# Two-layer hyperbolic graph network: attention aggregation, then weighted neighbour sums

A Trainium2 kernel in Tile, and a series of changes to it. Each change is traced through the code, then its result is given.

The kernel walks the destination nodes in four strips of 128-column blocks and, within a strip, the 26 source blocks j from 25 down to 0, grouped into rounds whose tiles are 1024 columns wide. Each round turns an adjacency tile into a mask, accumulates neighbour counts in the PSUM tile `pc` (kept as `behind(j)` rows), and multiplies sigmoid and distance terms into sums in `po`. A finished strip is handed to a generator, `post`, whose portions `advance` issues between later work and which ends by writing `s2` for the strip's blocks. Layer one takes each `behind(j)` row as power-of-two weights (rows 12 to 15 are stored decoded), accumulates `s2` times those weights in seven PSUM tiles, and applies the last weight matrix and the bias. Tile orders reads and writes in the order in which they are traced, layer one keeps PE, DVE and Activation in written order, and a range test in `flag` sends unusual inputs to a general path.

## The inputs

The reference program's inputs, by name, type and shape:

~~~text
x: float32 [3327, 64]
adj: float32 [3327, 3327]
L0_gnn_r: float32 [1]
L0_gnn_w_att: float32 [128, 1]
L0_gnn_b_att: float32 [1]
L1_gnn_weight: float32 [64, 64]
L1_gnn_bias: float32 [64]
~~~

## The kernel

This version passes the check below. Parts that the changes do not touch are left out, as marked.

~~~python
import math
from contextlib import ExitStack
import numpy as np
import concourse.bass as bass
import concourse.tile as tile
from concourse import mybir
from concourse.masks import make_identity
from concourse._compat import with_exitstack
F32 = mybir.dt.float32
F16 = mybir.dt.float16
BF16 = mybir.dt.bfloat16
I32 = mybir.dt.int32
U16 = mybir.dt.uint16
U8 = mybir.dt.uint8
AF = mybir.ActivationFunctionType
ALU = mybir.AluOpType
AX = mybir.AxisListType
PSUM = bass.MemoryType.PSUM
P = 128
N = 3327
NB = 26
NP = NB * P
D = 64
K = D + 2
STRIPS = [(0, 8), (8, 8), (16, 6), (22, 4)]
FMAX = 8 * P
JD = range(12, 16)
IN_ORDER = {mybir.EngineType.PE, mybir.EngineType.DVE, mybir.EngineType.Activation}
AHEAD, LOADS = 1, 4
EARLY = 3
SGB, ADB = 5, 5
ON_ACT = ((1, 2), (5, 8), (3, 4), (1, 2))
PORTIONS, LAST = (2, 4, 4, 8), 8
BIG, LATER, ACT = 4, 99, 100
ROUND = (3.5, 3.5, 2.8, 1.9)
LEAD = 4
GSTRIPS = [(0, 7), (7, 7), (14, 6), (20, 6)]
GFMAX = 7 * P
MIN_NORM = 1e-15
EPS_BALL = 0.004
EPS_LN = 1e-5
SMAX = 1.0 - 2.0**-23
S0 = 1.0 / 16
Q1 = math.sqrt(0.2)
Q0 = Q1 * 5.0 / 6.0
QK = 1.0 - 0.2 * 25.0 / 36.0
E_MIN = 2.0**-36
D_MIN = 2.0**-27
MAX_NEIGH = 100
LN2 = math.log(2.0)
OFF = 512.0
QMAX = 0.14
ZS = 64.0
QS = ZS * ZS / 2
WB = 936.0 / QS
WG = 4.885261340725196
WH = -0.0959413860521814
WA = 4.016768702491527
WD = 1.3535842460438006 / WA
KB = D + 7
HS = 1024.0
def halves(n):
    return [(a, min(a + 512, n)) for a in range(0, n, 512)]
def general(ctx, tc, x, adj_t, r, w_att, b_att, weight, bias, out):
    nc = tc.nc
    V, A = nc.vector, nc.scalar
    const = ctx.enter_context(tc.tile_pool(name="const", bufs=1))
    ident = const.tile([P, P], F32, name="ident")
    make_identity(nc, ident)
    upper = const.tile([P, P], BF16, name="upper")
    ones = const.tile([P, P], BF16, name="ones")
# ... lines 72 to 76 left out
    def column(value, name):
        t = const.tile([P, 1], F32, name=name)
        nc.gpsimd.memset(t, value)
        return t
    one_c = column(1.0, "one_c")
    q0_c = column(Q0, "q0_c")
    cnt_c = column(255.0 - OFF, "cnt_c")
    exp_c = column(-255.0 * LN2, "exp_c")
    def across(src, n, name):
        t = const.tile([P, n], F32, name=name)
        nc.sync.dma_start(t, bass.AP(tensor=src.tensor, offset=src.offset, ap=[[0, P], [1, n]]))
        return t
    x_sb = const.tile([P, NB, D], F32, name="x_sb")
    nc.sync.dma_start(x_sb, x.rearrange("(t p) d -> p t d", p=P))
    r_c = across(r, 1, "r_c")
    watt = across(w_att, 2 * D, "watt")
    batt = across(b_att, 1, "batt")
    bias_b = across(bias, D, "bias_b")
    w_sb = const.tile([D, D], F32, name="w_sb")
    nc.sync.dma_start(w_sb, weight)
    inv_r = const.tile([P, 1], F32, name="inv_r")
    V.reciprocal(inv_r, r_c)
    c_c = const.tile([P, 1], F32, name="c_c")
    V.tensor_mul(c_c, inv_r, inv_r)
    sqc = const.tile([P, 1], F32, name="sqc")
    V.scalar_tensor_tensor(sqc, inv_r, -1.0, inv_r, op0=ALU.mult, op1=ALU.max)
    absr = const.tile([P, 1], F32, name="absr")
    V.scalar_tensor_tensor(absr, r_c, -1.0, r_c, op0=ALU.mult, op1=ALU.max)
    maxnorm = const.tile([P, 1], F32, name="maxnorm")
    V.tensor_scalar(maxnorm, absr, 1.0 - EPS_BALL, None, op0=ALU.mult)
    c2_c = const.tile([P, 1], F32, name="c2_c")
    V.tensor_mul(c2_c, c_c, c_c)
    m2c = const.tile([P, 1], F32, name="m2c")
    V.tensor_scalar(m2c, c_c, -2.0, None, op0=ALU.mult)
    negc = const.tile([P, 1], F32, name="negc")
    V.tensor_scalar(negc, c_c, -1.0, None, op0=ALU.mult)
    def stat(name):
        return const.tile([P, NB], F32, name=name)
    def wide(t):
        return t[:, :, None].to_broadcast([P, NB, D])
    def rsqrt(pool, y, v):
        t = pool.tile([P, NB], F32, name="rs_t")
        A.activation(t, v, AF.Sqrt)
        V.reciprocal(y, t)
        V.tensor_mul(t, y, y)
        V.tensor_mul(t, t, v)
        V.tensor_scalar(t, t, -0.5, 1.5, op0=ALU.mult, op1=ALU.add)
        V.tensor_mul(y, y, t)
    def dot(pool, acc, a, b):
        t = pool.tile([P, NB, D], F32, name="dot_t")
        V.tensor_mul(t, a, b)
        V.tensor_reduce(acc, t, AX.X, ALU.add)
    def norm_relu(pool, dst, src):
        m = pool.tile([P, NB], F32, name="ln_m")
        y = pool.tile([P, NB], F32, name="ln_y")
        V.tensor_reduce(m, src, AX.X, ALU.add)
        V.tensor_scalar(m, m, 1.0 / D, None, op0=ALU.mult)
        V.tensor_sub(dst, src, wide(m))
        dot(pool, m, dst, dst)
        V.tensor_scalar(m, m, 1.0 / D, EPS_LN, op0=ALU.mult, op1=ALU.add)
        rsqrt(pool, y, m)
        V.tensor_mul(dst, dst, wide(y))
        V.tensor_scalar(dst, dst, 0.0, None, op0=ALU.max)
    def artanh2(s, a, b, z, n):
        V.tensor_scalar(b[:, :n], s, -2.0 * S0, -2.0 * SMAX, op0=ALU.min, op1=ALU.max)
        V.memset(b[:, n : n + 1], -2.0 * S0)
        V.tensor_scalar(s, s, -2.0 * S0, None, op0=ALU.max)
        A.activation(a[:, : n + 1], b[:, : n + 1], AF.Ln, bias=one_c, scale=-0.5)
        A.activation(b[:, : n + 1], b[:, : n + 1], AF.Ln, bias=one_c, scale=0.5)
        A.activation(z, s, AF.Square, scale=-0.5)
        A.activation(z, z, AF.Square, bias=q0_c, scale=Q1)
        V.scalar_tensor_tensor(z, z, QK, s, op0=ALU.add, op1=ALU.mult)
        V.scalar_tensor_tensor(a[:, :n], a[:, :n], a[:, n : n + 1], b[:, :n],
                               op0=ALU.subtract, op1=ALU.subtract)
        V.scalar_tensor_tensor(a[:, :n], a[:, :n], b[:, n : n + 1], z, op0=ALU.add, op1=ALU.subtract)
    h = const.tile([P, NB, D], F32, name="h")
# ... lines 153 to 158 left out
    hl_t = const.tile([K, NB, P], F32, name="hl_t")
    hw = const.tile([P, NB, D + 1], F32, name="hw")
    agg = const.tile([P, NB, D + 1], F32, name="agg")
    behind = const.tile([P, NB, NP], U8, name="behind")
    with tc.tile_pool(name="pre", bufs=1) as pre, tc.tile_pool(name="pre_ps", bufs=2, space=PSUM) as pre_ps:
# ... lines 164 to 169 left out
        x2c = pre.tile([P, NB], F32, name="x2c")
        V.tensor_scalar(x2c, x2, MIN_NORM, None, op0=ALU.max)
        y = pre.tile([P, NB], F32, name="y")
        rsqrt(pre, y, x2c)
        s = pre.tile([P, NB], F32, name="s")
        V.tensor_mul(s, x2c, y)
        V.tensor_scalar(s, s, sqc, -2.0, op0=ALU.mult, op1=ALU.mult)
        g = pre.tile([P, NB + 1], F32, name="g")
        g2 = pre.tile([P, NB + 1], F32, name="g2")
        g3 = pre.tile([P, NB], F32, name="g3")
# ... lines 180 to 187 left out
        hl = pre.tile([P, NB, K], F32, name="hl")
# ... lines 189 to 193 left out
        for b0 in range(0, NB, 4):
            nb = min(4, NB - b0)
            pt = pre_ps.tile([P, 4, P], F32, name="pt")
# ... lines 197 to 199 left out
    with tc.tile_pool(name="strip", bufs=1) as strip, tc.tile_pool(name="work", bufs=2) as work, \
            tc.tile_pool(name="ps", bufs=1, space=PSUM) as ps:
        for b0, nb in GSTRIPS:
            F = nb * P
            i0 = b0 * P
            blocks = slice(b0, b0 + nb)
            def wide_n(t):
                return t[:, blocks, None].to_broadcast([P, nb, D])
            fe = strip.tile([P, 7, K], F32, name="fe")
            fd = strip.tile([P, 7, K], F32, name="fd")
# ... lines 210 to 216 left out
            re = strip.tile([K, GFMAX], F32, name="re")
            rd = strip.tile([K, GFMAX], F32, name="rd")
            left_b = strip.tile([P, GFMAX], F32, name="left_b")
            pe = ps.tile([P, GFMAX], F32, name="pe")
            pd = ps.tile([P, GFMAX], F32, name="pd")
            pl = ps.tile([P, GFMAX], F32, name="pc")
# ... lines 223 to 230 left out
            later = strip.tile([P, GFMAX], BF16, name="later")
            po = ps.tile([P, GFMAX], F32, name="po")
            sig = {}
            for j in range(NB - 1, -1, -1):
                first, last = j == NB - 1, j == 0
                ad = work.tile([P, GFMAX], F32, name="ad", bufs=3)
                nc.sync.dma_start(ad[:, :F], adj_t[j * P : (j + 1) * P, i0 : i0 + F])
                mask = work.tile([P, GFMAX], BF16, name="mask")
                V.tensor_scalar(mask[:, :F], ad[:, :F], 0.0, None, op0=ALU.not_equal)
                pc = ps.tile([P, GFMAX], F32, name="pc")
# ... lines 241 to 249 left out
                if j % 2 == 1:
                    for jj in (j, j - 1):
                        sig[jj] = work.tile([P, GFMAX], F32, name="sg", bufs=3)
# ... lines 253 to 255 left out
                pe = ps.tile([P, GFMAX], F32, name="pe")
                pd = ps.tile([P, GFMAX], F32, name="pd")
# ... lines 258 to 260 left out
                e = work.tile([P, GFMAX], F32, name="e")[:, :F]
                d1 = work.tile([P, GFMAX + 1], F32, name="d")
# ... lines 263 to 266 left out
                y = work.tile([P, GFMAX], F32, name="y")[:, :F]
                a1 = work.tile([P, GFMAX + 1], F32, name="a")
# ... lines 269 to 275 left out
                z = work.tile([P, GFMAX], F32, name="z")[:, :F]
# ... lines 277 to 281 left out
            ot = strip.tile([D + 1, GFMAX], F32, name="ot")
            V.tensor_copy(ot[:, :F], po[: D + 1, :F])
            pa = ps.tile([P, GFMAX], F32, name="pe")
# ... lines 285 to 288 left out
    late = ctx.enter_context(tc.tile_pool(name="late", bufs=1))
    s3 = late.tile([P, NB, 3, D], BF16, name="s3")
    with tc.tile_pool(name="post", bufs=1) as post, tc.tile_pool(name="post_ps", bufs=2, space=PSUM) as post_ps:
        def small(name):
            return post.tile([P, NB], F32, name=name)
        v = agg[:, :, :D]
        sa, t0, t1, k, y2 = small("sa"), small("t0"), small("t1"), small("k"), small("y2")
        u = post.tile([P, NB, D], F32, name="u")
        w = post.tile([P, NB, D], F32, name="w")
# ... lines 298 to 335 left out
        for b in range(NB):
            pt = post_ps.tile([D, P], F32, name="pt")
            nc.tensor.transpose(pt, h[:, b, :], ident)
            ht = post.tile([D, P], F32, name="ht", bufs=2)
            A.copy(ht, pt)
            pw = post_ps.tile([P, D], F32, name="pw")
# ... lines 342 to 349 left out
    with tc.tile_pool(name="l1", bufs=2) as l1, tc.tile_pool(name="l1_ps", bufs=4, space=PSUM) as l1_ps:
        for b in range(NB):
            cols = slice(b * P, (b + 1) * P)
            ex = l1.tile([P, NB, P], BF16, name="ex")
            A.activation(ex, behind[:, :, cols], AF.Exp, bias=exp_c, scale=LN2)
            wt = l1.tile([P, NB, P], BF16, name="wt")
            V.scalar_tensor_tensor(wt, behind[:, :, cols], 255.5 - MAX_NEIGH, ex, op0=ALU.is_gt, op1=ALU.mult)
            po = l1_ps.tile([P, 3, D], F32, name="po")
            for j in range(NB):
                nc.tensor.matmul(po, wt[:, j, :], s3[:, j], start=(j == 0), stop=(j == NB - 1))
            o = l1.tile([P, D], F32, name="o", bufs=4)
# ... lines 361 to 364 left out
def fast(ctx, tc, x, adj_t, r, w_att, b_att, weight, bias, out, flag):
    nc = tc.nc
    V, A, G, T = nc.vector, nc.scalar, nc.gpsimd, nc.tensor
    const = ctx.enter_context(tc.tile_pool(name="f_const", bufs=1))
    x_sb = const.tile([P, NB, D], F32, name="x_sb")
# ... lines 370 to 373 left out
    def across(src, n, name):
        t = const.tile([P, n], F32, name=name)
        nc.gpsimd.dma_start(t, bass.AP(tensor=src.tensor, offset=src.offset, ap=[[0, P], [1, n]]))
        return t
    r_c = across(r, 1, "r_c")
    batt = across(b_att, 1, "batt")
    w_lr = const.tile([P, 2], F32, name="w_lr")
    w2 = const.tile([P, D], F32, name="w2")
    w2s = const.tile([P, D], F32, name="w2s")
    for half in (slice(0, D), slice(D, P)):
        nc.gpsimd.dma_start(w_lr[half], bass.AP(tensor=w_att.tensor, offset=w_att.offset, ap=[[1, D], [D, 2]]))
    def column(value, name):
        t = const.tile([P, 1], F32, name=name)
        G.memset(t, value)
        return t
    one_c = column(1.0, "one_c")
    q0_c = column(Q0, "q0_c")
    nhalf = const.tile([P, 8], F32, name="nhalf")
    G.memset(nhalf, -0.5)
    minus1 = const.tile([P, 8], F32, name="minus1")
    G.memset(minus1, -1.0)
    ident = const.tile([P, P], F32, name="ident")
    make_identity(nc, ident)
    id16 = const.tile([P, P], F16, name="id16")
    G.tensor_copy(id16, ident)
    cb = const.tile([P, P], BF16, name="cb")
    ca = const.tile([P, P], BF16, name="ca")
# ... lines 401 to 406 left out
    node = const.tile([P, NB], F32, name="node")
# ... lines 408 to 410 left out
    def scalar_col(name):
        return const.tile([P, 1], F32, name=name)
# ... lines 413 to 415 left out
    def guess(E, t, y, v):
        E.tensor_scalar(t.bitcast(I32), v.bitcast(I32), 1, None, op0=ALU.logical_shift_right)
        E.tensor_scalar(y.bitcast(I32), t.bitcast(I32), -1.0, float(0x5F3759DF), op0=ALU.mult, op1=ALU.add)
    def newton(E, t, y, v, steps):
        for _ in range(steps):
            E.tensor_mul(t, y, y)
            yield
            E.scalar_tensor_tensor(t, v, -0.5, t, op0=ALU.mult, op1=ALU.mult)
            yield
            E.scalar_tensor_tensor(y, t, 1.5, y, op0=ALU.add, op1=ALU.mult)
            yield
    def wide(t, n):
        return t[:, :, None].to_broadcast([P, n, D])
    x2, bal, balm, nrm, left, right, sv, su, sk, ih = (
        const.tile([P, NB], F32, name=n)
        for n in ("x2", "bal", "balm", "nrm", "left", "right", "sv", "su", "sk", "ih"))
    hw = const.tile([P, NB, D + 1], F32, name="hw")
    jz = const.tile([P, NB, P], F16, name="jz")
    ju = const.tile([P, NB, P], F16, name="ju")
    behind_hi = const.tile([P, NB - JD.stop, NP], U8, name="behind_hi")
    weight_of = const.tile([P, len(JD), NP], U16, name="weight_of")
    s2 = const.tile([P, NB, 2, D], F16, name="s2")
    left_d = tc.dram_tile([NP], F32, name="left_d")
    left_t = const.tile([NB, P], F32, name="left_t")
    post_pool = ctx.enter_context(tc.tile_pool(name="post", bufs=1))
    st = const.tile([P, 4], F32, name="st")
    behind_of = {}
    def behind(j):
        if j in JD:
            return weight_of[:, j - JD.start]
        return behind_of["lo"][:, j] if j < JD.start else behind_hi[:, j - JD.stop]
# ... lines 447 to 450 left out
    R = len(rounds)
    class Strip:
        pass
    strips = [Strip() for _ in STRIPS]
    for S, (b0, nb) in zip(strips, STRIPS):
        S.F, S.i0, S.hv, S.first = nb * P, b0 * P, halves(nb * P), True
    ad_of, mask_of, sg_of, pq_of = {}, {}, {}, {}
    def strip_in(k):
        S = strips[k]
        b0, nb = STRIPS[k]
        blocks = slice(b0, b0 + nb)
        iz = strip.tile([P, 8, P], F16, name="iz")[:, :nb]
        iu = strip.tile([KB, 8, P], F16, name="iu")[:, :nb]
        S.iz, S.iu = iz.rearrange("p b q -> p (b q)"), iu.rearrange("p b q -> p (b q)")
        if k > 0:
            nc.sync.dma_start(iz[:D], jz[D:, blocks])
            nc.sync.dma_start(iz[D:], jz[:D, blocks])
            nc.sync.dma_start(iu[:D], ju[:D, blocks])
            nc.sync.dma_start(iu[D:], ju[KB : KB + 7, blocks])
        S.left = strip.tile([P, FMAX], F32, name="left_b")
        if k > 0:
            nc.sync.dma_start(S.left[:, : S.F], bass.AP(tensor=left_d.tensor, offset=left_d.offset + S.i0,
                                                         ap=[[0, P], [1, S.F]]))
        return iz, iu
    def first_left():
        pl = ps.tile([P, FMAX], F32, name="po")
        for b in range(STRIPS[0][1]):
            T.transpose(pl[:, b * P : (b + 1) * P], left[:, b : b + 1].to_broadcast([P, P]), ident)
        return pl
    def left_to_dram(plt):
        T.transpose(plt[:NB, :], left, ident)
        V.tensor_copy(left_t, plt[:NB, :])
        nc.sync.dma_start(left_d.rearrange("(b p) -> b p", p=P), left_t)
    def part(n, t, j, a=0, b=None):
        k, lo, hi = rounds[n]
        F = strips[k].F
        return t[:, (j - lo) * F + a : (j - lo) * F + (F if b is None else b)]
    def span(n):
        k, lo, hi = rounds[n]
        return (hi - lo) * strips[k].F
    def js(n):
        k, lo, hi = rounds[n]
        return range(hi - 1, lo - 1, -1)
    def load(n):
        k, lo, hi = rounds[n]
        S = strips[k]
        ad_of[n] = ad = work.tile([P, FMAX], F32, name="ad", bufs=ADB)
        nc.sync.dma_start(ad[:, : span(n)].rearrange("p (b f) -> p b f", f=S.F),
                          adj_t[lo * P : hi * P, S.i0 : S.i0 + S.F].rearrange("(b p) f -> p b f", p=P))
    def edges(n):
        mask_of[n] = mask = work.tile([P, FMAX], BF16, name="mask", bufs=3)
        args = mask[:, : span(n)], ad_of[n][:, : span(n)]
        V.tensor_scalar(*args, 0.0, None, op0=ALU.not_equal)
    def count(n, j):
        k, lo, hi = rounds[n]
        S = strips[k]
        if S.first:
            S.pc = ps.tile([P, FMAX], F32, name="pc")
        now = part(n, mask_of[n], j)
        for f0, f1 in S.hv:
            if not S.first:
                T.matmul(S.pc[:, f0:f1], ca, S.before[:, f0:f1], start=False, stop=True, skip_group_check=True)
            T.matmul(S.pc[:, f0:f1], cb, now[:, f0:f1], start=S.first, stop=True, skip_group_check=True)
        S.before, S.first = now, False
    def read(n, j, on_act=None):
        k, lo, hi = rounds[n]
        S = strips[k]
        kept = behind(j)[:, S.i0 : S.i0 + S.F]
        num, den = ON_ACT[k]
        i = NB - 1 - j
        if on_act or (on_act is None and i * num // den != (i + 1) * num // den):
            A.activation(kept, S.pc[:, : S.F], AF.Relu, scale=128.0 if j in JD else 1.0)
        elif j in JD:
            V.tensor_scalar(kept, S.pc[:, : S.F], 0.0, 128.0, op0=ALU.max, op1=ALU.mult)
        else:
            V.tensor_scalar(kept, S.pc[:, : S.F], 0.0, None, op0=ALU.max)
    def sigmoids(n):
        S = strips[rounds[n][0]]
        sg_of[n] = sg = work.tile([P, FMAX], F32, name="sg", bufs=SGB)
        for j in js(n):
            A.activation(part(n, sg, j), S.left[:, : S.F], AF.Tanh, bias=right[:, j : j + 1], scale=0.5)
    def pair_one(n):
        w = span(n)
        sg = sg_of[n][:, :w]
        V.scalar_tensor_tensor(sg, sg, 1.0, ad_of.pop(n)[:, :w], op0=ALU.add, op1=ALU.mult)
    def pair_two(n):
        w = span(n)
        sg = sg_of[n][:, :w]
        V.scalar_tensor_tensor(sg, pq_of.pop(n)[:, :w], WD, sg, op0=ALU.add, op1=ALU.mult)
    def products(n):
        S = strips[rounds[n][0]]
        pq_of[n] = pq = ps.tile([P, FMAX], F32, name="pq", bufs=2)
        for j in js(n):
            for f0, f1 in S.hv:
                T.matmul(part(n, pq, j, f0, f1), ju[:KB, j, :], S.iu[:, f0:f1], start=True, stop=False)
                T.matmul(part(n, pq, j, f0, f1), jz[:, j, :], S.iz[:, f0:f1], start=False, stop=True)
    def total(n):
        k, lo, hi = rounds[n]
        S = strips[k]
        if hi == NB:
            S.po = ps.tile([P, FMAX], F32, name="po")
        for j in js(n):
            for f0, f1 in S.hv:
                T.matmul(S.po[: D + 1, f0:f1], hw[:, j, :], part(n, sg_of[n], j, f0, f1),
                         start=j == NB - 1, stop=j == 0)
    sums, pairs = ctx.enter_context(ExitStack()), ctx.enter_context(ExitStack())
    ps = sums.enter_context(tc.tile_pool(name="ps", bufs=1, space=PSUM))
    strip = pairs.enter_context(tc.tile_pool(name="strip", bufs=2))
    work = pairs.enter_context(tc.tile_pool(name="work", bufs=2))
# ... lines 560 to 564 left out
    pre = ahead.enter_context(tc.tile_pool(name="pre", bufs=1, side="right"))
    def small(name):
        return pre.tile([P, NB], F32, name=name)
    def between(*chains):
        chains = list(chains)
        while chains:
            chains = [c for c in chains if next(c, c) is not c]
    d, rl, sq, sr = (pre.tile([P, NB, D], F32, name=n) for n in ("d", "rl", "sq", "sr"))
    m, rs = (small(n) for n in ("m", "rs"))
    v2, y2, t2 = (pre.tile([P, 2, NB], F32, name=n) for n in ("v2", "y2", "t2"))
    v, y = v2[:, 0], y2[:, 0]
    for hs in node_halves:
        n = hs.stop - hs.start
        V.tensor_reduce(m[:, hs], x_sb[:, hs], AX.X, ALU.add)
        V.scalar_tensor_tensor(d[:, hs], wide(m[:, hs], n), -1.0 / D, x_sb[:, hs], op0=ALU.mult, op1=ALU.add)
        A.activation(sq[:, hs], d[:, hs], AF.Square)
        A.activation(rl[:, hs], d[:, hs], AF.Relu)
        A.activation(sr[:, hs], rl[:, hs], AF.Square)
    for hs in node_halves:
        V.tensor_reduce(v[:, hs], sq[:, hs], AX.X, ALU.add)
        V.tensor_reduce(rs[:, hs], sr[:, hs], AX.X, ALU.add)
    load_table = pre.tile([P, 1], F32, name="load_table")
    A.activation(load_table, one_c, AF.Ln)
    w_h = const.tile([P, 2, 2], F16, name="w_h")
# ... lines 589 to 605 left out
    def pair(t):
        return t.rearrange("p c b -> p (c b)")
# ... lines 608 to 611 left out
    zf = pre.tile([P, NB, D], F32, name="sq")
    nz = pre.tile([P, NB, 2, D], F16, name="d")
    nu = pre.tile([P, NB, KB + 7], F16, name="nu")
    nzi = pre.tile([P, 8, 2, D], F16, name="nzi")
    nui = pre.tile([P, 8, KB], F16, name="nui")
    ms, as_, yz, babs, x2c, yr, yv, s, g3 = (
        small(n) for n in ("ms", "as_", "yz", "babs", "x2c", "yr", "yv", "s", "g3"))
    g = pre.tile([P, NB + 1], F32, name="g")
    g2 = pre.tile([P, NB + 1], F32, name="g2")
# ... lines 621 to 638 left out
    def features(bs):
        V.tensor_mul(zf[:, bs], rl[:, bs], wide(yz[:, bs], bs.stop - bs.start))
    def turned_to(pt, bs, at):
        nzf = nz.rearrange("p b c d -> p b (c d)")
        n = bs.stop - bs.start
        for t, src, rows in ((0, nu, KB + 7), (n, nzf, P)):
            for b in range(n):
                T.transpose(pt[:rows, at + t + b, :], src[:, bs.start + b, :], id16)
    def kept(pt, bs, at):
        n = bs.stop - bs.start
        V.tensor_copy(ju[: KB + 7, bs], pt[: KB + 7, at : at + n, :])
        A.copy(jz[:, bs], pt[:, at + n : at + 2 * n, :])
# ... lines 651 to 678 left out
    pt = ps.tile([P, 16, P], F16, name="pq", bufs=2)
    for b in range(8):
        T.transpose(pt[:KB, b, :], nui[:, b, :], id16)
    pz = ps.tile([P, 16, P], F16, name="pq", bufs=2)
# ... lines 683 to 692 left out
    p3 = ps.tile([P, 16, P], F16, name="pq", bufs=2)
# ... lines 694 to 705 left out
    def gelus(n):
        pq = pq_of[n][:, : span(n)]
        A.activation(pq, pq, AF.Gelu, scale=-WG / QS)
        A.activation(pq, pq, AF.Gelu, scale=WH)
    def logits(bs, plr=None):
        if plr is None:
            plr = ps.tile([P, NB, 2], F32, name="po")
        for p in bs:
            for b in range(p.start, p.stop):
                z = iz[:, b, :] if p is first_i else jz[:, b, :]
                for part in (0, 1):
                    T.matmul(plr[:, b, :], z, w_h[:, part], start=part == 0, stop=part == 1)
        for p in bs:
            V.tensor_mul(left[:, p], plr[:, p, 0], yr[:, p])
            V.tensor_mul(right[:, p], plr[:, p, 1], yr[:, p])
            V.tensor_scalar(right[:, p], right[:, p], batt, 0.5, op0=ALU.add, op1=ALU.mult)
# ... lines 722 to 758 left out
    p5 = ps.tile([P, FMAX], F32, name="pq", bufs=2)
# ... lines 760 to 774 left out
    def last_of_ahead():
        V.tensor_scalar(balm, bal, MIN_NORM, None, op0=ALU.max)
        V.reciprocal(sk, balm)
        yield
        G.tensor_scalar(w2s, w2, 2.0**27 / HS, None, op0=ALU.mult)
        G.tensor_scalar(ih, babs, 2 / WA, None, op0=ALU.mult)
        G.tensor_mul(su, nrm, balm)
        G.tensor_mul(sv, bal, su)
        G.tensor_scalar(sk, sk, sqc, None, op0=ALU.mult)
        G.tensor_scalar(maxnorm, absr, 1.0 - EPS_BALL, None, op0=ALU.mult)
        G.tensor_mul(c2_c, c_c, c_c)
        G.tensor_scalar(m2c, c_c, -2.0, None, op0=ALU.mult)
        G.tensor_scalar(p2c, c_c, 2.0, None, op0=ALU.mult)
        ahead.close()
        behind_of["lo"] = ctx.enter_context(tc.tile_pool(name="lo", bufs=1, side="right", reuse_waits="tile")).tile(
            [P, JD.start, NP], U8, name="behind_lo")
        yield
    def range_steps():
        t1 = post_pool.tile([P, NB], F32, name="st1")
        V.tensor_mul(t1, nrm, node)
        V.tensor_reduce(st[:, 0:1], t1, AX.X, ALU.max)
        yield 2
        V.scalar_tensor_tensor(t1, x2, c_c, t1, op0=ALU.mult, op1=ALU.mult)
        V.tensor_reduce(st[:, 1:2], t1, AX.X, ALU.max)
        yield 2
        V.tensor_mul(t1, bal, node)
        V.tensor_reduce(st[:, 2:3], t1, AX.X, ALU.max)
        yield 2
        V.tensor_reduce(st[:, 3:4], t1, AX.X, ALU.min)
        V.tensor_scalar(st[:, 3:4], st[:, 3:4], -1.0, None, op0=ALU.mult)
    def in_range():
        pf = ps.tile([P, P], F32, name="pc")
        T.transpose(pf[:4, :], st, ident)
        st2 = post_pool.tile([4, 1], F32, name="st2")
        V.tensor_reduce(st2, pf[:4, :], AX.X, ALU.max)
        yield
        pf = ps.tile([P, P], F32, name="pc")
        T.transpose(pf[:1, :4], st2, ident[:4, :4])
        st3 = post_pool.tile([1, 4], F32, name="st3")
        V.tensor_copy(st3, pf[:1, :4])
        ok = post_pool.tile([1, 2], F32, name="ok")
        V.tensor_mul(ok, st3[:, 0:4:2], st3[:, 1:4:2])
        V.tensor_scalar(ok[:, 0:1], ok[:, 0:1], QMAX / 2, None, op0=ALU.is_le)
        V.tensor_scalar(ok[:, 1:2], ok[:, 1:2], 0.0, None, op0=ALU.is_equal)
        V.tensor_mul(ok[:, 0:1], ok[:, 0:1], ok[:, 1:2])
        V.tensor_scalar(flag, ok[:, 0:1], -1.0, 1.0, op0=ALU.mult, op1=ALU.add)
        yield
    class Asked:
        def __init__(self, engine, to):
            self.engine, self.to = engine, to
        def __getattr__(self, name):
            return lambda *args, **kwargs: self.to.append((getattr(self.engine, name), args, kwargs))
    def post(agg, k):
        pool = post_pool
        b0, nb = STRIPS[k]
        bs = slice(b0, b0 + nb)
        hidden = k + 1 < len(STRIPS)
        asked_of_w = []
        W = Asked(G if hidden else V, asked_of_w)
        def tile_of(name, *dims):
            return pool.tile([P, *dims], F32, name=name if hidden else name + "_last")
        def mul(y, a, b):
            W.tensor_mul(y, a, b)
        def muladd(y, a, scale, b):
            if hidden:
                W.tensor_scalar(y, a, scale, None, op0=ALU.mult)
                W.tensor_add(y, y, b)
            else:
                W.scalar_tensor_tensor(y, a, scale, b, op0=ALU.mult, op1=ALU.add)
        def scaled(y, a, scale, b):
            if hidden:
                W.tensor_scalar(y, a, scale, None, op0=ALU.mult)
                W.tensor_mul(y, y, b)
            else:
                W.scalar_tensor_tensor(y, a, scale, b, op0=ALU.mult, op1=ALU.mult)
        def power(y, v, exponent):
            asked_of_w.append((G.tensor_tensor, (y, v, exponent[:, :nb]), {"op": ALU.pow}))
        def root(y, v):
            power(y, v, nhalf)
            mul(rt, y, y)
            if hidden:
                mul(rt, rt, v)
                W.tensor_scalar(rt, rt, -0.5, 1.5, op0=ALU.mult, op1=ALU.add)
                mul(y, y, rt)
            else:
                W.scalar_tensor_tensor(rt, v, -0.5, rt, op0=ALU.mult, op1=ALU.mult)
                W.scalar_tensor_tensor(y, rt, 1.5, y, op0=ALU.add, op1=ALU.mult)
        def after(time):
            for do, args, kwargs in asked_of_w:
                do(*args, **kwargs)
                if not hidden:
                    yield from [LATER] * 2 if kwargs.get("op") == ALU.pow else [1]
            asked_of_w.clear()
            if hidden:
                yield from [LATER] * math.ceil(time / ROUND[k + 1])
        def both(t):
            return t[:, None, :].to_broadcast([P, 2, nb])
        hs, v, xs = hw[:, bs, :D], agg[:, :, :D], x_sb[:, bs]
        dots, of_sum, of_end = tile_of("dots", 3, nb), tile_of("of_sum", 2, nb), tile_of("of_end", 2, nb)
        d, e = tile_of("d", 2, nb), tile_of("e", 2, nb)
# ... lines 875 to 896 left out
        mul(t0, t0, sk[:, bs])
        yield from after(8.5)
        yield ACT
        A.activation(k_, t0, AF.Tanh)
# ... lines 901 to 910 left out
        if hidden:
# ... lines 912 to 914 left out
            mul(t1, t1, y2)
        else:
            W.reciprocal(t1, t1)
        mul(of_end, of_end, both(t1))
# ... lines 919 to 927 left out
        root(rn, y2)
        W.tensor_scalar(rn, rn, maxnorm, 1.0, op0=ALU.mult, op1=ALU.min)
        mul(of_end, of_end, both(rn))
        mul(of_end[:, 0], of_end[:, 0], ih[:, bs])
# ... lines 932 to 951 left out
        W.tensor_scalar(rn, rn, HS, None, op0=ALU.mult)
        yield from after(6)
        V.scalar_tensor_tensor(w, w, 0.0, wide(rn, nb), op0=ALU.max, op1=ALU.mult)
        yield BIG
        yield ACT
        A.copy(s2[:, bs, 0], w)
        yield 0
        V.tensor_sub(s2[:, bs, 1], w, s2[:, bs, 0])
        yield BIG
    def strip_out(k):
        S = strips[k]
        S.ot = work.tile([P, FMAX], F32, name="sg", bufs=SGB)[: D + 1]
        for f0, f1 in S.hv:
            if f0 == 0:
                V.tensor_copy(S.ot[:, f0:f1], S.po[: D + 1, f0:f1])
            else:
                A.copy(S.ot[:, f0:f1], S.po[: D + 1, f0:f1])
    def turn(k):
        pa = ps.tile([P, FMAX], F32, name="po")
        for b in range(STRIPS[k][1]):
            c0 = (b // 4) * 512 + (b % 4) * (D + 1)
            T.transpose(pa[:, c0 : c0 + D + 1], strips[k].ot[:, b * P : (b + 1) * P], ident[: D + 1, : D + 1])
        return pa
    def per_node(k, pa):
        nb = STRIPS[k][1]
        agg = post_pool.tile([P, nb, D + 1], F32, name="agg_last" if k + 1 == len(STRIPS) else "agg")
        for c in range(0, nb, 4):
            m = min(4, nb - c)
            to, of = agg[:, c : c + m], pa[:, c * P : c * P + m * (D + 1)].rearrange("p (b d) -> p b d", b=m)
            if c == 0:
                V.tensor_copy(to, of)
            else:
                A.copy(to, of)
        return post(agg, k)
    class Stage:
        def __init__(self, portions):
            self.portions, self.asked = portions, False
    def advance(portions):
        for stage in stages:
            while portions > 0 and not stage.asked:
                portion = next(stage.portions, LATER)
                stage.asked = portion == ACT
                if portion >= LATER:
                    break
                portions -= portion
    def asked_of_act():
        for stage in stages:
            if stage.asked:
                next(stage.portions)
                stage.asked = False
    def finish():
        for stage in stages:
            for _ in stage.portions:
                pass
        stages.clear()
    stages, rest_of_ahead = [Stage(range_steps())], last_of_ahead()
    range_end = in_range()
    load(LOADS)
    load(LOADS + 1)
    for n in range(2, R):
        k, lo, hi = rounds[n]
        m, w = n + AHEAD, span(n)
        ended, turned = (n > i and rounds[n - i - 1][1] == 0 for i in (1, 2))
        if n + LOADS < R:
            if rounds[n + LOADS][2] == NB:
                strip_in(rounds[n + LOADS][0])
            load(n + LOADS)
        fresh = EARLY <= m < R
        two = fresh and len(js(m)) == 2
        if two:
            count(m, js(m)[0])
        early = n >= 4 and not turned
        if turned:
            pa = turn(k - 1)
        elif early:
            total(n - 2)
        gelus(n)
        asked_of_act()
        if turned:
            finish()
            stages.append(Stage(per_node(k - 1, pa)))
        pair_one(n)
        if EARLY <= m + 1 < R:
            edges(m + 1)
        if n == 2:
            for j in js(2):
                read(2, j, True)
        if n < 4:
            products(n + 1)
        if two:
            read(m, js(m)[0])
        if fresh:
            count(m, js(m)[-1])
        if n + 1 < R:
            sigmoids(n + 1)
        if fresh:
            read(m, js(m)[-1])
        if 4 <= n < R - 1:
            products(n + 1)
        if n == 2:
            total(1)
        if ended:
            strip_out(k - 1)
        if hi - lo > 1:
            advance(PORTIONS[k])
        pair_two(n)
        if n < 4:
            next(rest_of_ahead)
            continue
        advance(PORTIONS[k])
        if turned:
            total(n - 2)
# ... lines 1064 to 1066 left out
    total(R - 1)
    strip_out(len(STRIPS) - 1)
    pa = turn(len(STRIPS) - 1)
    pairs.close()
    late = STRIPS[-1][0]
    order = [*JD, *range(JD.start), *range(JD.stop, late)]
    chunks = halves(NP)
    with tc.tile_pool(name="l1", bufs=2, reuse_waits="tile") as l1, tc.manual_schedule(engines=IN_ORDER):
        decoded = 0
        def decode(j):
            nonlocal decoded
            if j in JD:
                return behind(j)
            wt = l1.tile([P, NP], U16, name="wt", bufs=7)
            decoded += 1
            if decoded % 2:
                A.activation(wt, behind(j), AF.Copy, scale=128.0)
            else:
                V.tensor_scalar(wt, behind(j), 128.0, None, op0=ALU.mult)
            return wt
        every = [*order, *range(late, NB)]
        weights = {j: decode(j) for j in every[: len(JD) + 1]}
        stages.append(Stage(per_node(len(STRIPS) - 1, pa)))
        sums.close()
        l1_ps = ctx.enter_context(tc.tile_pool(name="l1_ps", bufs=1, space=PSUM, reuse_waits="tile"))
        pw = [l1_ps.tile([P, f1 - f0], F32, name=f"pw{n}") for n, (f0, f1) in enumerate(chunks)]
        def add(j, wt, n):
            f0, f1 = chunks[n]
            T.matmul(pw[n], s2[:, j].rearrange("p c d -> p (c d)"), wt[:, f0:f1].bitcast(BF16),
                     start=j == order[0], stop=j == NB - 1)
        def bias(b0, nb):
            xb = x_sb[:, b0 : b0 + nb]
            G.tensor_add(xb, xb, bias_b[:, None, :].to_broadcast([P, nb, D]))
        for i, j in enumerate(order):
            for jn in every[: i + 1 + LEAD]:
                if jn not in weights:
                    weights[jn] = decode(jn)
            asked_of_act()
            advance(LAST)
            for n in range(len(chunks)):
                add(j, weights[j], n)
            if i % 4 == 3 and i < STRIPS[-2][0]:
                bias(i - 3, 4)
        finish()
        bias(STRIPS[-2][0], late - STRIPS[-2][0])
        bias(late, NB - late)
        for j in range(late, NB):
            if j not in weights:
                weights[j] = decode(j)
        ow = [l1.tile([P, 512], F32, name="ow", bufs=4)[:, : f1 - f0] for f0, f1 in chunks]
        def close(n):
            f0, f1 = chunks[n]
            b0, nb = f0 // P, (f1 - f0) // P
            for b in range(nb):
                T.matmul(pw[n][:, b * D : (b + 1) * D], ow[n][:, b * P : (b + 1) * P], w2s, start=True, stop=True)
            o = l1.tile([P, 4, D], F32, name="o", bufs=4)
            V.tensor_add(o[:, :nb], pw[n][:, : nb * D].rearrange("p (b d) -> p b d", d=D), x_sb[:, b0 : b0 + nb])
            full = nb if b0 + nb < NB else nb - 1
            nc.sync.dma_start(out[f0 : f0 + full * P, :].rearrange("(b p) d -> p b d", p=P), o[:, :full])
            if full < nb:
                nc.scalar.dma_start(out[f0 + full * P : N, :], o[: N - f0 - full * P, full])
        for n in range(len(chunks)):
            for j in range(late, NB):
                add(j, weights[j], n)
            if n % 2:
                A.copy(ow[n], pw[n])
            else:
                V.tensor_copy(ow[n], pw[n])
            if n > 1:
                close(n - 2)
        close(len(chunks) - 2)
        close(len(chunks) - 1)
@with_exitstack
def gnn_kernel(
    ctx: ExitStack,
    tc: tile.TileContext,
    x: bass.AP,
    adj_t: bass.AP,
    r: bass.AP,
    w_att: bass.AP,
    b_att: bass.AP,
    weight: bass.AP,
    bias: bass.AP,
    out: bass.AP,
):
    keep = ctx.enter_context(tc.tile_pool(name="keep", bufs=1))
    flag = keep.tile([1, 1], I32, name="flag")
    args = (x, adj_t, r, w_att, b_att, weight, bias, out)
    with ExitStack() as inner:
        fast(inner, tc, *args, flag)
    cond = tc.nc.values_load(flag)
    with tc.If(cond > 0):
        with ExitStack() as inner:
            general(inner, tc, *args)
def kernel(x, adj, L0_gnn_r, L0_gnn_w_att, L0_gnn_b_att, L1_gnn_weight, L1_gnn_bias):
    import concourse.bacc as bacc
    from concourse.bass_utils import run_bass_kernel_spmd
    pad = NP - N
    given = {
        "x": np.pad(np.asarray(x), ((0, pad), (0, 0))),
        "adj_t": np.pad(np.asarray(adj).T, ((0, pad), (0, pad))),
        "r": np.asarray(L0_gnn_r),
        "w_att": np.asarray(L0_gnn_w_att).reshape(-1),
        "b_att": np.asarray(L0_gnn_b_att),
        "weight": np.asarray(L1_gnn_weight),
        "bias": np.asarray(L1_gnn_bias),
    }
    nc = bacc.Bacc("TRN2", target_bir_lowering=False, num_devices=1)
    arrays, args = {}, []
    for name, a in given.items():
        a = np.ascontiguousarray(a)
        arrays[f"in_{name}"] = a
        args.append(nc.dram_tensor(f"in_{name}", a.shape, mybir.dt.from_np(a.dtype), kind="ExternalInput").ap())
    args.append(nc.dram_tensor("out", (N, D), F32, kind="ExternalOutput").ap())
    with tile.TileContext(nc) as tc:
        gnn_kernel(tc, *args)
    res = run_bass_kernel_spmd(nc, [arrays], core_ids=[0])
    return res.results[0]["out"]
~~~

## The check

Each version is built for the chip and then run in the instruction-level simulator with its race detector on. The run must end, and the outputs must be finite and agree with the reference within bounds. A version can fail by a data race (a PSUM bank conflict among them), a semaphore race, a deadlock, NaN or inf, wrong values, a read of memory that it has not written, or a refusal by the build. The simulator fills memory that was never written with NaN and refuses most reads of bytes that still belong to an earlier tile. Tile gives a tile its slot at its first write; tiles of one tag take their slots in the order in which the code first writes them, while other ready work may be reordered; a deadlock over slots is found when the kernel is built.

## Change 1, to the kernel above

~~~diff
--- before.py
+++ after.py
@@ -1125,6 +1125,7 @@
             nc.sync.dma_start(out[f0 : f0 + full * P, :].rearrange("(b p) d -> p b d", p=P), o[:, :full])
             if full < nb:
                 nc.scalar.dma_start(out[f0 + full * P : N, :], o[: N - f0 - full * P, full])
+        general_too = nc.values_load(flag)
         for n in range(len(chunks)):
             for j in range(late, NB):
                 add(j, weights[j], n)
@@ -1136,6 +1137,7 @@
                 close(n - 2)
         close(len(chunks) - 2)
         close(len(chunks) - 1)
+    return general_too
 @with_exitstack
 def gnn_kernel(
     ctx: ExitStack,
@@ -1153,9 +1155,8 @@
     flag = keep.tile([1, 1], I32, name="flag")
     args = (x, adj_t, r, w_att, b_att, weight, bias, out)
     with ExitStack() as inner:
-        fast(inner, tc, *args, flag)
-    cond = tc.nc.values_load(flag)
-    with tc.If(cond > 0):
+        general_too = fast(inner, tc, *args, flag)
+    with tc.If(general_too > 0):
         with ExitStack() as inner:
             general(inner, tc, *args)
 def kernel(x, adj, L0_gnn_r, L0_gnn_w_att, L0_gnn_b_att, L1_gnn_weight, L1_gnn_bias):
~~~

The change moves `values_load(flag)` into `fast`, ahead of the closing chunk loop, and returns the value for `tc.If`. Two things are to be checked: whether each engine's load of `flag` is ordered after the last `V.tensor_scalar` of `in_range` inside the manually scheduled block, and whether `general_too` still holds that value when `tc.If(general_too > 0)` tests it.

`flag` is written by the last `V.tensor_scalar` of `in_range`, in the same step that takes the second `pf = ps.tile([P, P], F32, name="pc")`. The pool `ps` ends at `sums.close()`, above the `order` loop, so that step is issued ahead of `general_too = nc.values_load(flag)`. Tile tracks the write of `flag` and gives each engine's load a wait on it. Under `tc.manual_schedule(engines=IN_ORDER)` PE, DVE and Activation keep the written order. The vector write comes earlier in that order than every load, so no load waits for an instruction behind it.

The loads leave the value in registers. From there to `return general_too` stand `add`, the copies of `pw` and `close` for n = 0 to 6. Their slices are Python integers, and these lines neither load a register nor write `flag`. Leaving `inner` closes the pools of `fast`, but `flag` belongs to `keep` and the value is no longer in memory in any case. `tc.If(general_too > 0)` therefore tests what `in_range` computed.

Verdict: it passes the check.

Result: the version passed the check.

## Change 2, to the kernel above

~~~diff
--- before.py
+++ after.py
@@ -34,6 +34,7 @@
 BIG, LATER, ACT = 4, 99, 100
 ROUND = (3.5, 3.5, 2.8, 1.9)
 LEAD = 4
+ACT_DECODES = 3
 GSTRIPS = [(0, 7), (7, 7), (14, 6), (20, 6)]
 GFMAX = 7 * P
 MIN_NORM = 1e-15
@@ -512,16 +513,22 @@
                 T.matmul(S.pc[:, f0:f1], ca, S.before[:, f0:f1], start=False, stop=True, skip_group_check=True)
             T.matmul(S.pc[:, f0:f1], cb, now[:, f0:f1], start=S.first, stop=True, skip_group_check=True)
         S.before, S.first = now, False
+    def by_parity(t):
+        return t.rearrange("p (r k) -> p r k", r=2)
     def read(n, j, on_act=None):
         k, lo, hi = rounds[n]
         S = strips[k]
         kept = behind(j)[:, S.i0 : S.i0 + S.F]
         num, den = ON_ACT[k]
         i = NB - 1 - j
+        of = S.pc[:, : S.F]
+        if j in JD:
+            kept = by_parity(weight_of[:, j - JD.start])[:, :, S.i0 // 2 : (S.i0 + S.F) // 2]
+            of = of.rearrange("p (k r) -> p r k", r=2)
         if on_act or (on_act is None and i * num // den != (i + 1) * num // den):
-            A.activation(kept, S.pc[:, : S.F], AF.Relu, scale=128.0 if j in JD else 1.0)
+            A.activation(kept, of, AF.Relu, scale=128.0 if j in JD else 1.0)
         elif j in JD:
-            V.tensor_scalar(kept, S.pc[:, : S.F], 0.0, 128.0, op0=ALU.max, op1=ALU.mult)
+            V.tensor_scalar(kept, of, 0.0, 128.0, op0=ALU.max, op1=ALU.mult)
         else:
             V.tensor_scalar(kept, S.pc[:, : S.F], 0.0, None, op0=ALU.max)
     def sigmoids(n):
@@ -1070,7 +1077,8 @@
     pairs.close()
     late = STRIPS[-1][0]
     order = [*JD, *range(JD.start), *range(JD.stop, late)]
-    chunks = halves(NP)
+    chunks = [(q, r) for q in range(3) for r in range(2)] + [(3, None)]
+    widths = [512] * 6 + [256]
     with tc.tile_pool(name="l1", bufs=2, reuse_waits="tile") as l1, tc.manual_schedule(engines=IN_ORDER):
         decoded = 0
         def decode(j):
@@ -1079,20 +1087,24 @@
                 return behind(j)
             wt = l1.tile([P, NP], U16, name="wt", bufs=7)
             decoded += 1
-            if decoded % 2:
-                A.activation(wt, behind(j), AF.Copy, scale=128.0)
+            to = by_parity(wt)
+            if decoded % ACT_DECODES == 1:
+                A.activation(to, behind(j).rearrange("p (k r) -> p r k", r=2), AF.Copy, scale=128.0)
             else:
-                V.tensor_scalar(wt, behind(j), 128.0, None, op0=ALU.mult)
+                pairs_of = behind(j).bitcast(U16)
+                V.tensor_scalar(to[:, 0], pairs_of, 0xFF, 7, op0=ALU.bitwise_and, op1=ALU.logical_shift_left)
+                V.tensor_scalar(to[:, 1], pairs_of, 0xFF00, 1, op0=ALU.bitwise_and, op1=ALU.logical_shift_right)
             return wt
         every = [*order, *range(late, NB)]
         weights = {j: decode(j) for j in every[: len(JD) + 1]}
         stages.append(Stage(per_node(len(STRIPS) - 1, pa)))
         sums.close()
         l1_ps = ctx.enter_context(tc.tile_pool(name="l1_ps", bufs=1, space=PSUM, reuse_waits="tile"))
-        pw = [l1_ps.tile([P, f1 - f0], F32, name=f"pw{n}") for n, (f0, f1) in enumerate(chunks)]
+        pw = [l1_ps.tile([P, f], F32, name=f"pw{n}") for n, f in enumerate(widths)]
         def add(j, wt, n):
-            f0, f1 = chunks[n]
-            T.matmul(pw[n], s2[:, j].rearrange("p c d -> p (c d)"), wt[:, f0:f1].bitcast(BF16),
+            q, r = chunks[n]
+            w = by_parity(wt.bitcast(BF16))[:, :, 512 * q : min(512 * q + 512, NP // 2)]
+            T.matmul(pw[n], s2[:, j].rearrange("p c d -> p (c d)"), w if r is None else w[:, r],
                      start=j == order[0], stop=j == NB - 1)
         def bias(b0, nb):
             xb = x_sb[:, b0 : b0 + nb]
@@ -1113,29 +1125,38 @@
         for j in range(late, NB):
             if j not in weights:
                 weights[j] = decode(j)
-        ow = [l1.tile([P, 512], F32, name="ow", bufs=4)[:, : f1 - f0] for f0, f1 in chunks]
-        def close(n):
-            f0, f1 = chunks[n]
-            b0, nb = f0 // P, (f1 - f0) // P
-            for b in range(nb):
-                T.matmul(pw[n][:, b * D : (b + 1) * D], ow[n][:, b * P : (b + 1) * P], w2s, start=True, stop=True)
-            o = l1.tile([P, 4, D], F32, name="o", bufs=4)
-            V.tensor_add(o[:, :nb], pw[n][:, : nb * D].rearrange("p (b d) -> p b d", d=D), x_sb[:, b0 : b0 + nb])
-            full = nb if b0 + nb < NB else nb - 1
-            nc.sync.dma_start(out[f0 : f0 + full * P, :].rearrange("(b p) d -> p b d", p=P), o[:, :full])
-            if full < nb:
-                nc.scalar.dma_start(out[f0 + full * P : N, :], o[: N - f0 - full * P, full])
+        kept_of = [l1.tile([P, min(NP - 1024 * q, 1024)], F32, name="ow" if q < 3 else "ow_last", bufs=2 if q < 3 else 1)
+                   for q in range(4)]
+        def copied(n):
+            q, r = chunks[n]
+            to = kept_of[q].rearrange("p (k r) -> p r k", r=2)
+            if r is None:
+                V.tensor_copy(to, by_parity(pw[n]))
+            elif r == 0:
+                V.tensor_copy(to[:, 0], pw[n])
+            else:
+                A.copy(to[:, 1], pw[n])
+        def close(q):
+            for h in range(0, 8 if q < 3 else 2, 4):
+                b0 = 8 * q + h
+                nb = min(4, NB - b0)
+                pc = pw[2 * q + h // 4]
+                for b in range(nb):
+                    T.matmul(pc[:, b * D : (b + 1) * D], kept_of[q][:, (h + b) * P : (h + b + 1) * P], w2s, start=True, stop=True)
+                o = l1.tile([P, 4, D], F32, name="o", bufs=4)
+                V.tensor_add(o[:, :nb], pc[:, : nb * D].rearrange("p (b d) -> p b d", d=D), x_sb[:, b0 : b0 + nb])
+                full = nb if b0 + nb < NB else nb - 1
+                f0 = b0 * P
+                nc.sync.dma_start(out[f0 : f0 + full * P, :].rearrange("(b p) d -> p b d", p=P), o[:, :full])
+                if full < nb:
+                    nc.scalar.dma_start(out[f0 + full * P : N, :], o[: N - f0 - full * P, full])
         for n in range(len(chunks)):
             for j in range(late, NB):
                 add(j, weights[j], n)
-            if n % 2:
-                A.copy(ow[n], pw[n])
-            else:
-                V.tensor_copy(ow[n], pw[n])
-            if n > 1:
-                close(n - 2)
-        close(len(chunks) - 2)
-        close(len(chunks) - 1)
+            copied(n)
+            if n > 0 and n % 2 == 0:
+                close(n // 2 - 1)
+        close(3)
 @with_exitstack
 def gnn_kernel(
     ctx: ExitStack,
~~~

The change stores the layer-one weights with even columns before odd ones, decodes byte pairs with bit operations, and interleaves the sums again in `copied`. Two things are to be checked: whether `read`, both branches of `decode`, `add` and `copied` agree on each column's place, and whether `kept_of` under two "ow" buffers and each reused `pw` are overwritten only after their last read.

`by_parity` splits 3328 columns into two halves of 1664, so column c belongs at (c % 2) * 1664 + c // 2. For j in `JD`, `read` takes `of` as pairs and stores parity r at `S.i0 // 2` + k. The Activation branch of `decode` permutes in the same way. The vector branch takes bytes 2k and 2k + 1 as one 16-bit word: the low byte shifted left by 7 and the high byte shifted right by 1 from bit 8 are both the byte times 128, placed in halves 0 and 1. `add` gives `pw[2q + r]` the nodes 1024q + 2k + r, and `pw[6]` both parities of the last 256. `copied` writes column 2k + r of `kept_of[q]`, so every node returns to its place.

`kept_of[0]`, `[1]` and `[2]` are first written at n = 0, 2 and 4. `close(0)` is issued at n = 2, so the last read of the slot that `kept_of[2]` takes stands ahead of its first write. `close(q)` overwrites `pw[2 * q]` and `pw[2 * q + 1]` only after `copied(2q + 1)`, and `close(3)` follows `copied(6)`.

Verdict: it passes the check.

Result: the version passed the check.

## Change 3, to the kernel above

~~~diff
--- before.py
+++ after.py
@@ -22,17 +22,18 @@
 NP = NB * P
 D = 64
 K = D + 2
-STRIPS = [(0, 8), (8, 8), (16, 6), (22, 4)]
+STRIPS = [(0, 8), (8, 8), (16, 8), (24, 2)]
 FMAX = 8 * P
 JD = range(12, 16)
 IN_ORDER = {mybir.EngineType.PE, mybir.EngineType.DVE, mybir.EngineType.Activation}
 AHEAD, LOADS = 1, 4
 EARLY = 3
 SGB, ADB = 5, 5
-ON_ACT = ((1, 2), (5, 8), (3, 4), (1, 2))
-PORTIONS, LAST = (2, 4, 4, 8), 8
+ON_ACT = ((1, 2), (5, 8), (5, 8), (1, 4))
+PORTIONS, LAST = (2, 4, 4, 4), 8
 BIG, LATER, ACT = 4, 99, 100
-ROUND = (3.5, 3.5, 2.8, 1.9)
+ROUND = (3.5, 3.5, 3.5, 2.3)
+STEP = 1.45
 LEAD = 4
 GSTRIPS = [(0, 7), (7, 7), (14, 6), (20, 6)]
 GFMAX = 7 * P
@@ -866,7 +867,10 @@
                     yield from [LATER] * 2 if kwargs.get("op") == ALU.pow else [1]
             asked_of_w.clear()
             if hidden:
-                yield from [LATER] * math.ceil(time / ROUND[k + 1])
+                spent = 0
+                while spent < time:
+                    spent += clock["step"] or ROUND[k + 1]
+                    yield LATER
         def both(t):
             return t[:, None, :].to_broadcast([P, 2, nb])
         hs, v, xs = hw[:, bs, :D], agg[:, :, :D], x_sb[:, bs]
@@ -999,11 +1003,11 @@
             if stage.asked:
                 next(stage.portions)
                 stage.asked = False
-    def finish():
-        for stage in stages:
-            for _ in stage.portions:
+    def finish(left=0):
+        while len(stages) > left:
+            for _ in stages.pop(0).portions:
                 pass
-        stages.clear()
+    clock = {"step": None}
     stages, rest_of_ahead = [Stage(range_steps())], last_of_ahead()
     range_end = in_range()
     load(LOADS)
@@ -1017,9 +1021,9 @@
                 strip_in(rounds[n + LOADS][0])
             load(n + LOADS)
         fresh = EARLY <= m < R
-        two = fresh and len(js(m)) == 2
-        if two:
-            count(m, js(m)[0])
+        several = list(js(m)) if fresh and len(js(m)) > 1 else []
+        if several:
+            count(m, several[0])
         early = n >= 4 and not turned
         if turned:
             pa = turn(k - 1)
@@ -1031,6 +1035,9 @@
             finish()
             stages.append(Stage(per_node(k - 1, pa)))
         pair_one(n)
+        if several:
+            read(m, several[0])
+            count(m, several[1])
         if EARLY <= m + 1 < R:
             edges(m + 1)
         if n == 2:
@@ -1038,15 +1045,22 @@
                 read(2, j, True)
         if n < 4:
             products(n + 1)
-        if two:
-            read(m, js(m)[0])
-        if fresh:
+        if several:
+            products(n + 1)
+            read(m, several[1])
+            if len(several) > 2:
+                count(m, several[2])
+                read(m, several[2])
+        elif fresh:
             count(m, js(m)[-1])
         if n + 1 < R:
             sigmoids(n + 1)
-        if fresh:
+        if several[3:]:
+            count(m, several[3])
+            read(m, several[3])
+        elif fresh and not several:
             read(m, js(m)[-1])
-        if 4 <= n < R - 1:
+        if 4 <= n < R - 1 and not several:
             products(n + 1)
         if n == 2:
             total(1)
@@ -1086,6 +1100,7 @@
             return wt
         every = [*order, *range(late, NB)]
         weights = {j: decode(j) for j in every[: len(JD) + 1]}
+        clock["step"] = STEP
         stages.append(Stage(per_node(len(STRIPS) - 1, pa)))
         sums.close()
         l1_ps = ctx.enter_context(tc.tile_pool(name="l1_ps", bufs=1, space=PSUM, reuse_waits="tile"))
@@ -1103,6 +1118,8 @@
                     weights[jn] = decode(jn)
             asked_of_act()
             advance(LAST)
+            if j == STRIPS[-2][0]:
+                finish(1)
             for n in range(len(chunks)):
                 add(j, weights[j], n)
             if i % 4 == 3 and i < STRIPS[-2][0]:
~~~

The change regroups the strips to eight, eight, eight and two, reworks `count`/`read` for four-block rounds, paces stages by `clock`, and adds `finish(1)` in the `order` loop. Two things are to be checked: whether each `j` is counted once in order and read before the next `count` alters `S.pc`, and whether `finish(1)` gets `s2[:, 16:24]` written before `add` reads it.

In a four-block round, `count(m, several[0])` stands early in round n. After `pair_one(n)` come `read(m, several[0])` and `count(m, several[1])`, then `read(m, several[1])`, `count` and `read` of `several[2]`, and, behind `sigmoids(n + 1)`, those of `several[3]`. Four counts alternate with four reads, so each read of `S.pc` is traced ahead of the next matmul into it, and after a strip's first block `S.before` is the preceding block. The 26 blocks make six such rounds and one of two, where `len(several) > 2` and `several[3:]` are false. `products(n + 1)` runs once, since the later call asks for `not several`.

At the last strip's turn `finish()` empties `stages` and strip 2's stage is appended; strip 3's follows ahead of the `order` loop. Block 16 comes at i = 16. There `finish(1)` finds two stages, pops strip 2's and runs it through `V.tensor_sub(s2[:, bs, 1], w, s2[:, bs, 0])`. The `add` calls for j = 16 stand below it, so both halves of `s2[:, 16:24]` are written ahead of every read.

Verdict: it passes the check.

Result: the version passed the check.

## Change 4, on top of change 3

~~~diff
--- before.py
+++ after.py
@@ -22,7 +22,7 @@
 NP = NB * P
 D = 64
 K = D + 2
-STRIPS = [(0, 8), (8, 8), (16, 8), (24, 2)]
+STRIPS = [(0, 8), (8, 8), (16, 6), (22, 4)]
 FMAX = 8 * P
 JD = range(12, 16)
 IN_ORDER = {mybir.EngineType.PE, mybir.EngineType.DVE, mybir.EngineType.Activation}
~~~

The change sets the last two entries of `STRIPS` back to six and four blocks, keeping the reworked loop and pacing. Two things are to be checked: whether the `several` branches count and read both blocks of a two-block round exactly once and in turn, and whether `finish(1)` at `STRIPS[-2][0]` completes `s2[:, 16:22]` before `add` reads it.

The last strip now has `S.F` = 512, so 1024 columns hold two blocks and 26 blocks make 13 rounds. With `several` = [hi - 1, lo], the code issues `count(m, several[0])`, then `read(m, several[0])`, `count(m, several[1])`, `products(n + 1)` and `read(m, several[1])`. `len(several) > 2` is false and `several[3:]` is empty. Both `elif` branches are closed to a non-empty `several`, and the later `products(n + 1)` asks for `not several`. That makes two counts, two reads in turn and one set of products. Strip 2 has `S.F` = 768, one block per round; there `several` is empty and the `elif` branches count and read that block once.

`late` is 22 and `order` is 12 to 15, 0 to 11, 16 to 21, so `STRIPS[-2][0]` = 16 is reached at i = 16. `stages` then holds strip 2's and strip 3's generators, because `finish()` cleared the list before strip 2's was appended. `finish(1)` pops the first and drains whatever is left of it, so the `A.copy` and `V.tensor_sub` into `s2[:, 16:22]` are issued by then. `add` for j = 16 is written below that call, and Tile makes its matmuls wait for those writes.

Verdict: it passes the check.

Result: the version passed the check.

## Change 5, on top of change 3

~~~diff
--- before.py
+++ after.py
@@ -1035,9 +1035,6 @@
             finish()
             stages.append(Stage(per_node(k - 1, pa)))
         pair_one(n)
-        if several:
-            read(m, several[0])
-            count(m, several[1])
         if EARLY <= m + 1 < R:
             edges(m + 1)
         if n == 2:
~~~

The change removes the `read` of `several[0]` and the `count` of `several[1]` that followed `pair_one(n)`. Two things are to be checked: whether every mask of a several-block round still enters `S.pc` through `count` with `S.before` being the preceding block, and whether every `behind(j)` row is written over the last strip's columns before `decode` or `add` reads it.

In a four-block round there remain `count(m, several[0])`, `read(m, several[1])`, then `count` and `read` of `several[2]` and of `several[3]`. The mask of `several[1]` never enters `S.pc`, and when `several[2]` is counted `S.before` is the part of `several[0]`. The counts are therefore wrong, which is a fault by itself, but it shows only in the numbers.

`several[0]` is j = 25, 21, 17, 13, 9, 5 and 1, and no line reads `S.pc` into those rows for columns 3072 to 3327. Rows below 12 lie in `behind_lo`, which takes the right-hand space that `ahead.close()` freed from `pre`. Bytes of it that no `read` writes still belong to a tile of `pre`. `every[: len(JD) + 1]` decodes block 0, whose row is written. At i = 1 `every[: i + 1 + LEAD]` adds block 1, and `V.tensor_scalar(wt, behind(j), 128.0, None, op0=ALU.mult)` takes the whole row, the stale 256 bytes included. Row 13 of `weight_of` has the same gap, but `add` for 13 is written below that decode. On a chip the leftover bytes would pass for counts.

Verdict: it reads memory that it has not written, or goes out of bounds.

Result: the version read memory that it had not written, or went out of bounds.

~~~text
RuntimeError: Attempt to read data for sbuf tensor behind_lo_561 (id: 104) accessed memory that's potentially conflicting with
  - d_208 (line 614, id: 68)
~~~

## Change 6, on top of change 3

~~~diff
--- before.py
+++ after.py
@@ -867,10 +867,7 @@
                     yield from [LATER] * 2 if kwargs.get("op") == ALU.pow else [1]
             asked_of_w.clear()
             if hidden:
-                spent = 0
-                while spent < time:
-                    spent += clock["step"] or ROUND[k + 1]
-                    yield LATER
+                yield from [LATER] * math.ceil(time / ROUND[k + 1])
         def both(t):
             return t[:, None, :].to_broadcast([P, 2, nb])
         hs, v, xs = hw[:, bs, :D], agg[:, :, :D], x_sb[:, bs]
~~~

The change makes `after` yield `math.ceil(time / ROUND[k + 1])` times instead of accumulating `clock["step"]`. Two things are to be checked: whether strip 2's remaining portions, `finish(1)` included, write `s2[:, 16:24]` before `add` reads it, and whether each earlier stage issues its last use of "agg" before the next `per_node` writes that tag.

For a hidden strip `after` now yields `math.ceil(time / ROUND[k + 1])` times; with `ROUND[3]` = 2.3 that is 4 for `after(8.5)` and 3 for `after(6)` of strip 2. This sets how many portions `advance` gets through, not what is issued in the end. At i = 16 of the `order` loop j is 16 = `STRIPS[-2][0]`, and `stages` holds strip 2's and strip 3's generators. `finish(1)` pops the first and drains it whatever number of yields is left, so the `A.copy` and the `V.tensor_sub` into `s2[:, 16:24]` are issued by then. The seven `add` calls for j = 16 follow in the same iteration, so the writes are traced ahead of the reads.

`per_node` writes "agg" for strips 0, 1 and 2 and "agg_last" for strip 3. In the `if turned:` branch `finish()` stands above `stages.append(Stage(per_node(k - 1, pa)))`. The earlier generator has then issued all its instructions, its last use of "agg" among them, before the next tile of that tag is first written. `post_pool` has one buffer, and Tile makes that write wait for those uses.

Verdict: it passes the check.

Result: the version passed the check.

## Change 7, on top of change 2

~~~diff
--- before.py
+++ after.py
@@ -1087,13 +1087,10 @@
                 return behind(j)
             wt = l1.tile([P, NP], U16, name="wt", bufs=7)
             decoded += 1
-            to = by_parity(wt)
-            if decoded % ACT_DECODES == 1:
-                A.activation(to, behind(j).rearrange("p (k r) -> p r k", r=2), AF.Copy, scale=128.0)
+            if decoded % 2:
+                A.activation(wt, behind(j), AF.Copy, scale=128.0)
             else:
-                pairs_of = behind(j).bitcast(U16)
-                V.tensor_scalar(to[:, 0], pairs_of, 0xFF, 7, op0=ALU.bitwise_and, op1=ALU.logical_shift_left)
-                V.tensor_scalar(to[:, 1], pairs_of, 0xFF00, 1, op0=ALU.bitwise_and, op1=ALU.logical_shift_right)
+                V.tensor_scalar(wt, behind(j), 128.0, None, op0=ALU.mult)
             return wt
         every = [*order, *range(late, NB)]
         weights = {j: decode(j) for j in every[: len(JD) + 1]}
~~~

The change makes `decode` write `wt` by one multiplication by 128 in plain column order, alternating between the two engines. Two things are to be checked: whether the column order in `wt` is the one that `add` selects through `by_parity` and `weight_of` holds, and whether `copied` places each column of `pw` at its own node in `kept_of`.

`decode` now fills `wt` in plain order: position p holds the weight of node p, for both engines' branches. `add` still takes `by_parity(wt.bitcast(BF16))`, whose half r starts at position 1664 * r, and gives `pw[2q + r]` the positions 1664r + 512q + k. `read` still stores `weight_of` with even columns before odd ones. For j = 12 to 15 those positions hold nodes 1024q + 2k + r; for the 22 decoded blocks they hold nodes 1664r + 512q + k. Both kinds are accumulated into the same `pw` column.

`copied` writes column k of `pw[2q + r]` to column 2k + r of `kept_of[q]`, which is node 1024q + 2k + r. That is right for the four stored blocks only. Node 1 has q = 0, r = 1 and k = 0, so from each decoded block it gets the weight of node 1664; node 2 gets that of node 1. Apart from nodes 0 and 3327, where both orders agree, each output row sums 22 of 26 source blocks with another node's weights. Every byte is written and every read is ordered, so the fault appears as wrong values.

Verdict: it gives wrong values.

Result: the version gave wrong values.

~~~text
output 0 (3327, 64): relative error 1.032e+00 (under 2e-2 is asked for); farthest at (669, 39): -2.386944532394409 for 1.2960108518600464
~~~
